# A change to a kernel

A Trainium2 kernel in raw Bass. Each change is traced through the code before it is run; then its result is given, and at the end why.

## The inputs

From the reference program:

~~~python
kernel_name = 'mk_adaln_d1_jaxref_r8_e7e124'
~~~

The reference program's inputs, by name, type and shape:

~~~text
L0_attn_hidden_states: float32 [8, 256, 128]
L0_attn_ln1_g: float32 [128]
L0_attn_ln1_b: float32 [128]
L0_attn_wq: float32 [128, 128]
L0_attn_bq: float32 [128]
L0_attn_wk: float32 [128, 128]
L0_attn_bk: float32 [128]
L0_attn_wv: float32 [128, 128]
L0_attn_bv: float32 [128]
L0_attn_wproj: float32 [128, 128]
L0_attn_bproj: float32 [128]
L0_attn_ln2_g: float32 [128]
L0_attn_ln2_b: float32 [128]
L0_attn_w1: float32 [128, 512]
L0_attn_b1: float32 [512]
L0_attn_w2: float32 [512, 128]
L0_attn_b2: float32 [128]
L0_ffn_Wg: float32 [8, 128, 128]
L0_ffn_Wu: float32 [8, 128, 128]
L0_ffn_Wd: float32 [8, 128, 128]
L0_ffn_Wr: float32 [128, 8]
L0_ffn_temperature: float32 [1]
L0_c: float32 [8, 128]
L0_wmod: float32 [128, 768]
~~~

## The kernel

This version passes the check below. Parts that the changes do not touch are left out, as marked.

~~~python
from contextlib import ExitStack
import concourse.bass as bass
from concourse import mybir
from concourse.alu_op_type import AluOpType as ALU
F32 = mybir.dt.float32
BF16 = mybir.dt.bfloat16
F32R = mybir.dt.float32r
ACT = mybir.ActivationFunctionType
AX_X = mybir.AxisListType.X
P = 128
B, S, D = 8, 256, 128
TPB = S // P
NT = B * TPB
NH, HD = 16, 8
H2 = NH // 2
WIN = 64
PAD = WIN // 4
LINE = S + 2 * PAD
TERMS = 6
DEEP = 3
ROWS = HD * TERMS
MROWS = ROWS + 2
VC = 2 * HD
FF = 4
E = 8
GT = 4
NG = NT // GT
GW = GT * P
LAG = 6
PIECES = 4
EPS = 1e-5
SCALE = float(HD) ** -0.5
CA, SA, GA, GB = range(4)
LN1G, LN1B, BQ, BK, BV, LN2G, LN2B, B1 = range(8)
ZONE_MID = 0.36787944117144233
ZONE_LOW = 0.21231792754821915
ZONE_HIGH = 0.5
EARLY = 5
def build(nc, x, wqkvp, w1, w2, wg, wu, wd, wr, temp, c_t, wmod, cols, rows, ident, alpha, vmask,
          earlier, out):
    ctx = ExitStack()
    def sb(name, shape, dt=F32):
        return ctx.enter_context(nc.sbuf_tensor(name, shape, dt))
    def sem(name):
        return ctx.enter_context(nc.semaphore(name))
    ahead_by = {}
    def counts_from(s, n):
        ahead_by[s.name] = n
        return s
    def after(s, n):
        return (max(n, 0) if isinstance(n, int) else n) + ahead_by.get(s.name, 0)
    def apart(eng):
        eng.sem_inc(waits_met, 1)
    def ds(i, n):
        return slice(i, i + n) if isinstance(i, int) else bass.ds(i, n)
    with ctx:
        wa = sb("wa", [P, 4, D])
        w1s = sb("w1s", [P, FF, P])
# ... lines 59 to 67 left out
        col = sb("col", [P, 7 + FF])
# ... lines 69 to 78 left out
        scb = sb("scb", [P, B, P])
# ... lines 80 to 97 left out
        prob = sb("prob", [P, 2, H2, 2, WIN])
        pvs = sb("pvs", [P, 4, P])
        rsum = sb("rsum", [P, NH, 2])
        fac = sb("fac", [P, NH, 2])
        ctxn = sb("ctxn", [P, 2, 2, D])
        ctxt = sb("ctxt", [P, S])
        xh2 = [sb(f"xh2{i}", [P, GT, D]) for i in range(2)]
        h2t = sb("h2t", [P, NT * P])
        resb = sb("resb", [P, GT, D])
        comb = sb("comb", [P, GT, D])
        rt = [sb(f"rt{i}", [P, NT, E]) for i in range(5)]
        rc = [sb(f"rc{i}", [P, NT, E, E]) for i in range(2)]
        gsign = sb("gsign", [P, B, D])
        rsm = [sb(f"rsm{i}", [P, NT]) for i in range(3)]
        sg = [sb(f"sg{i}", [P, GW]) for i in range(2)]
        acc = sb("acc", [P, GT, D])
        fin = sb("fin", [P, GT, D])
        with ExitStack() as attention:
            vb = [attention.enter_context(nc.sbuf_tensor(f"vb{i}", [P, 2, NH, 2, 2, VC], F32)) for i in range(2)]
            qst = [[attention.enter_context(nc.sbuf_tensor(f"qst{i}{eo}", [P, H2, LINE], BF16)) for eo in range(2)]
                   for i in range(DEEP)]
            kst = [attention.enter_context(nc.sbuf_tensor(f"kst{i}", [P, H2, LINE], BF16)) for i in range(DEEP)]
            parts_of = [attention.enter_context(nc.sbuf_tensor(f"parts{i}", [P, 3, 2, LINE], BF16)) for i in range(2)]
        gt = sb("gt", [P, FF, GW])
        wpart = sb("wpart", [P, 2, E, P], F32R)
        wrest = sb("wrest", [P, 2, E, P], F32R)
        h3part = sb("h3part", [P, NT * P], F32R)
        h3rest = sb("h3rest", [P, NT * P], F32R)
        h3t = sb("h3t", [P, NT * P])
        hh = [sb(f"hh{i}", [P, GW]) for i in range(E)]
        psa, psb = [ctx.enter_context(nc.psum_tensor(f"pair{i}", [P, 2, 512], F32)) for i in range(2)]
        bk = [pair[:, i, :] for pair in (psa, psb) for i in range(2)]
        bk += [ctx.enter_context(nc.psum_tensor(f"bank{i}", [P, 512], F32)) for i in range(4, 8)]
        (psv, pst), (w0b, w1b) = bk[4:6], bk[6:8]
        scr = nc.dram_tensor("stack_scratch", [B, 2, TERMS, P, LINE], BF16, kind="Internal").ap()
        waits_met = sem("waits_met")
        x_first, x_second, x_rest = sem("x_first"), sem("x_second"), sem("x_rest")
        c_loaded, wms_loaded = sem("c_loaded"), sem("wms_loaded")
        small_loaded, wa_loaded = sem("small_loaded"), sem("wa_loaded")
        late_loaded, moe_loaded = sem("late_loaded"), sem("moe_loaded")
# ... lines 138 to 144 left out
        mod_ready = sem("mod_ready")
# ... lines 146 to 156 left out
        v_done, v_ready = sem("v_done"), sem("v_ready")
        a_done, max_done = sem("a_done"), sem("max_done")
        mp_step = sem("mp_step")
        mt_done, mt_ready = sem("mt_done"), sem("mt_ready")
        mrow_ready = [sem(f"mrow_ready{i}") for i in range(2)]
        b_done, exp_done = sem("b_done"), sem("exp_done")
        pv_done = sem("pv_done")
        pvs_ready, pt_done = sem("pvs_ready"), sem("pt_done")
        norm_step = sem("norm_step")
        ctx_done, ctxt_ready = sem("ctx_done"), sem("ctxt_ready")
        proj_done, att_ready = sem("proj_done"), sem("att_ready")
        ln2_step, ln2_root = sem("ln2_step"), sem("ln2_root")
        gate_a_step, gate_b_step = sem("gate_a_step"), sem("gate_b_step")
        xh2_ready = sem("xh2_ready")
        t2_done, h2t_ready = sem("t2_done"), sem("h2t_ready")
        w1_done, gelu_done = sem("w1_done"), sem("gelu_done")
        w2_done = sem("w2_done")
        resb_ready = sem("resb_ready")
        comb_step = sem("comb_step")
        ln3_step, ln3_root = sem("ln3_step"), sem("ln3_root")
        t3_done, h3t_ready = sem("t3_done"), sem("h3t_ready")
        h3rest_ready = sem("h3rest_ready")
        wpart_ready, wrest_ready = sem("wpart_ready"), sem("wrest_ready")
        router_done = sem("router_done")
        rt_step, rt_exp = sem("rt_step"), sem("rt_exp")
        gate_done, up_done = sem("gate_done"), sem("up_done")
        silu_done, hh_ready = sem("silu_done"), sem("hh_ready")
        down_done = sem("down_done")
# ... lines 185 to 188 left out
                 h2t_ready, t2_done]
        for s in ahead:
            counts_from(s, 1)
        counts_from(out_stored, 16)
        def finish(eng, g):
            eng.wait_ge(acc_step, after(acc_step, GT * E * (g + 1)))
            eng.wait_ge(out_stored, after(out_stored, 16 * g))
            gb = modb[:, ds(2 * g, 2), GB:GB + 1, :].broadcast_to([P, 2, TPB, D])
            eng.tensor_tensor(fin[:].rearrange("p (b k) d -> p b k d", b=2),
                              acc[:].rearrange("p (b k) d -> p b k d", b=2), gb, ALU.mult).then_inc(fin_step, 1)
            eng.wait_ge(fin_step, after(fin_step, 2 * g + 1))
            eng.tensor_tensor(fin[:], fin[:], xs[:, ds(GT * g, GT), :], ALU.add).then_inc(fin_step, 1)
        def gate(eng, c, sign, step):
            eng.wait_ge(mod_ready, after(mod_ready, 2 * B))
            g_v = modb[:, :, c, :]
            eng.tensor_scalar(sign, g_v, 0.0, 0.5, ALU.is_ge, ALU.subtract).then_inc(step, 1)
            eng.wait_ge(step, after(step, 1))
            eng.tensor_tensor(g_v, g_v, sign, ALU.mult).then_inc(step, 1)
            eng.wait_ge(step, after(step, 2))
            eng.tensor_scalar(g_v, g_v, 0.125, 4.0, ALU.max, ALU.mult).then_inc(step, 1)
            eng.wait_ge(step, after(step, 3))
            eng.tensor_tensor(g_v, g_v, sign, ALU.mult).then_inc(step, 1)
            eng.wait_ge(step, after(step, 4))
        block = ctx.enter_context(nc.Block())
        def group_normed(b):
            return b - (B - NG + 1) if b >= B - NG + 1 else None
        @block.sync
        def _(sp):
            def write_terms(b, k):
                parts = parts_of[b % 2]
                queries = ((0, 3, parts[:, 0:1, 0, :].broadcast_to([P, 3, LINE])),
                           (3, 2, parts[:, 1:2, 0, :].broadcast_to([P, 2, LINE])),
                           (5, 1, parts[:, 2:3, 0, :]))
                keys = ((0, 3, parts[:, :, 1, :]), (3, 2, parts[:, 0:2, 1, :]), (5, 1, parts[:, 0:1, 1, :]))
                dst = scr[b, k].rearrange("t p n -> p t n")
                for t0, n, src in (queries, keys)[k]:
                    sp.dma_start(dst[:, t0:t0 + n, :], src).then_inc((q_written, k_written)[k][b % 2], 16)
            def write_parts(b):
                sp.wait_ge(parts_step, after(parts_step, 3 * (b + 1)))
                write_terms(b, 0)
                write_terms(b, 1)
            def read_stack(b, k, stack, written, ready):
                sp.wait_ge(written[b % 2], after(written[b % 2], 48 * (b // 2 + 1)))
                rows_of = scr[b, k].rearrange("t (d h) n -> (t d) h n", h=NH)
                for r in range(2):
                    sp.dma_start(stack[64 * r:64 * r + ROWS], rows_of[:, H2 * r:H2 * r + H2, :]).then_inc(ready, 16)
            def read_stacks(b):
                n = b % DEEP
                if b >= DEEP:
                    sp.wait_ge(b_done, after(b_done, 8 * (b - DEEP + 1)))
                read_stack(b, 0, qst[n][0], q_written, stack_ready[n])
                read_stack(b, 1, kst[n], k_written, stack_ready[n])
            def write_mrow(b, hf):
                sp.wait_ge(mt_ready, after(mt_ready, 2 * b + hf + 1))
                for par in range(2):
                    r, at = 64 * par + ROWS, 16 * par
                    sp.dma_start(qst[b % DEEP][hf][r:r + 2, :, 32 * hf:32 * hf + S],
                                 mt[hf][at:at + 16, :]
                                 ).then_inc(mrow_ready[hf], 16)
# ... lines 248 to 256 left out
            sp.dma_start(wa[:], wqkvp.rearrange("p (c d) -> p c d", c=4)).then_inc(wa_loaded, 16)
            sp.dma_start(xs[:, 2 * TPB:NT], x_v[:, 2 * TPB:NT]).then_inc(x_rest, 16)
            sp.wait_ge(warm_ready, after(warm_ready, 1))
            for n in range(DEEP):
# ... lines 261 to 277 left out
            def load_late():
                for dst, src in ((w1s, w1.rearrange("p (c d) -> p c d", c=FF)),
                                 (w2s, w2.rearrange("p (c d) -> p c d", c=FF))):
                    sp.dma_start(dst[:], src).then_inc(late_loaded, 16)
            def load_moe():
                for dst, src in ((wgs, wg.rearrange("p (e i) -> p e i", e=E)),
                                 (wus, wu.rearrange("p (e i) -> p e i", e=E)),
                                 (wds, wd.rearrange("p (e d) -> p e d", e=E)), (wrs, wr),
                                 (temps, temp.rearrange("(o n) -> o n", o=1).broadcast_to([P, 1])),
                                 (earl, earlier.rearrange("o e f -> o e f").broadcast_to([P, E, E]))):
                    sp.dma_start(dst[:], src).then_inc(moe_loaded, 16)
            def step(b):
                if b + 2 < B:
                    read_stacks(b + 2)
                if b + 1 < B:
                    write_mrow(b + 1, 0)
                if b + 3 < B:
                    write_parts(b + 3)
                if b + 1 < B:
                    write_mrow(b + 1, 1)
                if b == B - 3:
                    load_late()
                elif b == B - 2:
                    load_moe()
# ... lines 302 to 310 left out
        def _(pe):
            def keep_busy(n):
                for _ in range(n):
                    pe.matmul(psv[:, S:2 * S], ones[:, 0:P], ones[:], start=True, stop=True)
            def modulation(b, bank):
                pe.wait_ge(scb_ready, after(scb_ready, 1 if b < 2 else 2))
                pe.matmul(bank[:], scb[:, b, :], wms[:, 0:4, :], start=True, stop=True).then_inc(mod_done, 1)
            def transpose_x(b):
                pe.wait_ge(ln_dve, after(ln_dve, 14 * (b + 1)))
                for k in range(TPB):
                    m = pe.transpose(w0b[:, k * P:(k + 1) * P], x1h[:, k, :], idf[:])
                m.then_inc(xt_done, 1)
            def project_qk(b):
                n = b % 2
                pe.wait_ge(x1t_ready, after(x1t_ready, 2 * (b + 1)))
                pe.matmul(w0b[:, 0:LINE], wa[:, 0, :], x1t[n][:], start=True, stop=True)
                pe.matmul(w1b[:, 0:LINE], wa[:, 1, :], x1t[n][:], start=True, stop=True
                          ).then_inc(qk_done, 1)
            def project_v(b, eo):
                n = b % 2
                pe.wait_ge(x1v_ready, after(x1v_ready, b + 1))
                for sel in range(2):
                    j, at = 2 * eo + sel, 32 * eo + P * sel
                    m = pe.matmul(w0b[:, j * P:(j + 1) * P], x1v[n][:, at:at + P], wa[:, 2, :],
                                  start=True, stop=True)
                m.then_inc(v_done, 1)
            def spans(eo, sel):
                return [(half, 32 * (4 * sel + 2 * half + eo)) for half in range(2)]
# ... lines 339 to 368 left out
            def transpose_m(b, hf):
                pe.wait_ge(mp_step, after(mp_step, 4 * b + 2 * hf + 2))
                pe.wait_ge(norm_step, after(norm_step, 3 * (2 * b + hf - 2)))
                for sel in range(2):
                    m = pe.transpose(pst[0:32, 64 * sel:64 * sel + 64].bitcast(BF16),
                                     mp[:, sel].rearrange("p a c h -> p (a c h)"), idb[:])
                m.then_inc(mt_done, 1)
# ... lines 376 to 390 left out
            def turn_sums(b, eo):
                pe.wait_ge(pvs_ready, after(pvs_ready, 2 * b + eo + 1))
                pe.wait_ge(norm_step, after(norm_step, 3 * (2 * b + eo)))
                pe.wait_ge(mt_ready, after(mt_ready, min(2 * b + eo + 3, 2 * B)))
                for k in range(4):
                    m = pe.transpose(pst[:, k * P:(k + 1) * P], pvs[:, k, :], idf[:])
                m.then_inc(pt_done, 1)
            def gather_context(b):
                pe.wait_ge(norm_step, after(norm_step, 6 * (b + 1)))
                for eo in range(2):
                    for half in range(2):
                        at = 32 * eo + WIN * half
                        dst = w1b[:, at:at + 2 * P].rearrange("p (s q) -> p s q", s=2)[:, :, 0:WIN]
                        m = pe.matmul(dst, ctxn[:, eo, half, :], idf[:], start=(eo == half == 0), stop=True,
                                      skip_group_check=True)
                m.then_inc(ctx_done, 1)
            def project_out(b):
                pe.wait_ge(ctxt_ready, after(ctxt_ready, b + 1))
                for k in range(TPB):
                    m = pe.matmul(w1b[:, k * P:(k + 1) * P], ctxt[:, k * P:(k + 1) * P], wa[:, 3, :],
                                  start=True, stop=True)
                m.then_inc(proj_done, 1)
            def turn_tokens(g):
                pe.wait_ge(xh2_ready, after(xh2_ready, g + 1))
                if g < 2:
                    pe.wait_ge(max_done, after(max_done, 4 * B))
                else:
                    pe.wait_ge(h2t_ready, after(h2t_ready, g - 1))
                for k in range(GT):
                    m = pe.transpose(bk[g % 2][:, k * P:(k + 1) * P], xh2[g % 2][:, k, :], idf[:])
                m.then_inc(t2_done, 1)
            def first(g, c):
                pe.wait_ge(h2t_ready, after(h2t_ready, g + 1))
                if g:
                    pe.wait_ge(gelu_done, after(gelu_done, FF * (g - 1) + c + 1))
                elif c < 2:
                    pe.wait_ge(exp_done, after(exp_done, 4 * B))
                elif c == 2:
                    pe.wait_ge(norm_step, after(norm_step, 6 * B))
                pe.matmul(bk[2 + c][:], w1s[:, c, :], h2t[:, GW * g:GW * (g + 1)], start=True, stop=True
                          ).then_inc(w1_done, 1)
            for s in ahead:
                pe.sem_inc(s, 1)
            pe.sem_inc(out_stored, 16)
            pe.wait_ge(warm_ready, after(warm_ready, 1))
            keep_busy(18)
            pe.wait_ge(wms_loaded, after(wms_loaded, 16))
            modulation(0, bk[0])
            modulation(1, bk[1])
            pe.wait_ge(sc_step, after(sc_step, 3))
            for j in range(2):
                m = pe.matmul(w0b[:, B * j:B * j + B], wms[:, 4 + j, :], sce[:, 3, :], start=True, stop=True)
            m.then_inc(modt_done, 1)
# ... lines 444 to 452 left out
            modulation(5, bk[5])
            pe.wait_ge(mod_ready, after(mod_ready, 4))
            modulation(6, bk[0])
            modulation(7, bk[1])
            pe.wait_ge(qk_ready, after(qk_ready, 4))
            transpose_x(1)
            pe.wait_ge(mod_ready, after(mod_ready, 10))
            keep_busy(5)
            project_qk(1)
# ... lines 462 to 468 left out
            keep_busy(8)
            pe.wait_ge(mod_ready, after(mod_ready, 2 * B))
            scores_a(0, 0)
            project_qk(2)
# ... lines 473 to 542 left out
            def second(g, c):
                if c == 0 and g:
                    pe.wait_ge(comb_step, after(comb_step, 3 * g - 2))
                pe.wait_ge(gelu_done, after(gelu_done, FF * g + c + 1))
                for k in range(GT):
                    m = pe.matmul(bk[6][:, k * P:(k + 1) * P], gt[:, c, k * P:(k + 1) * P], w2s[:, c, :],
                                  start=(c == 0 and k == 0), stop=(c == FF - 1), skip_group_check=True)
                m.then_inc(w2_done, 1)
            def turn_normed(g, bank):
                pe.wait_ge(ln3_step, after(ln3_step, 13 * (g + 1)))
                if g < 2:
                    pe.wait_ge(h2t_ready, after(h2t_ready, NG))
                for k in range(GT):
                    m = pe.transpose(bank[:, k * P:(k + 1) * P], xh2[g % 2][:, k, :], idf[:])
                m.then_inc(t3_done, 1)
            def router(g):
                pe.wait_ge(h3t_ready, after(h3t_ready, 4 * (g + 1)))
                if g == 0:
                    pe.wait_ge(moe_loaded, after(moe_loaded, 96))
                for k in range(GT):
                    t = GT * g + k
                    m = pe.matmul(bk[7][:, E * t:E * t + E], h3t[:, t * P:(t + 1) * P], wrs[:], start=True, stop=True)
                m.then_inc(router_done, 1)
            def by_parts(bank, w, g, e):
                tokens, tokens_rest = h3part[:, ds(GW * g, GW)], h3rest[:, ds(GW * g, GW)]
                pe.matmul(bank[:], wpart[:, w, e, :], tokens_rest, start=True, stop=False)
                pe.matmul(bank[:], wrest[:, w, e, :], tokens, start=False, stop=False)
                return pe.matmul(bank[:], wpart[:, w, e, :], tokens, start=False, stop=True)
            def gate_up(g, e):
                u = E * g + e
                if e == 0:
                    pe.wait_ge(h3rest_ready, after(h3rest_ready, g + 1))
                pe.wait_ge(silu_done, after(silu_done, u - 1))
                by_parts(bk[e % 2], 0, g, e).then_inc(gate_done, 1)
                pe.wait_ge(hh_ready, after(hh_ready, u - 1))
                by_parts(bk[2 + e % 2], 1, g, e).then_inc(up_done, 1)
            def down(u, e):
                pe.wait_ge(hh_ready, after(hh_ready, u + 1))
                pe.wait_ge(acc_step, after(acc_step, GT * (u - 1)))
                for k in range(GT):
                    m = pe.matmul(bk[4 + e % 2][:, k * P:(k + 1) * P], hh[e][:, k * P:(k + 1) * P], wds[:, e, :],
                                  start=True, stop=True)
                m.then_inc(down_done, 1)
# ... lines 586 to 614 left out
        def _(act):
            def copy_mod(b, bank):
                act.wait_ge(mod_done, after(mod_done, b + 1))
                act.activation(modb[:, ds(b, 1), CA, :], bank[:, 0:D], ACT.Identity, bias=1.0).then_inc(mod_ready, 1)
                act.activation(modb[:, ds(b, 1), SA:, :], bank[:, D:4 * D], ACT.Copy).then_inc(mod_ready, 1)
            def copy_xt(b):
                n = b % 2
                act.wait_ge(xt_done, after(xt_done, b + 1))
                act.wait_ge(qk_done, after(qk_done, b - 1))
                act.wait_ge(x1v_ready, after(x1v_ready, b - 1))
                act.activation(x1t[n][:, PAD:PAD + S], w0b[:, 0:S], ACT.Identity, bias=col[:, LN1B:LN1B + 1],
                               scale=col[:, LN1G:LN1G + 1]).then_inc(x1t_ready, 1)
                ends = w0b[:, 0:2 * (S - PAD)].rearrange("p (a c) -> p a c", a=2)[:, :, 0:PAD]
                pads = x1t[n][:].rearrange("p (a c) -> p a c", a=2)
                act.activation(pads[:, 0, 0:PAD], ends[:, 0, :], ACT.Identity, bias=col[:, LN1B:LN1B + 1],
                               scale=col[:, LN1G:LN1G + 1])
                act.activation(pads[:, 1, LINE // 2 - PAD:], ends[:, 1, :], ACT.Identity,
                               bias=col[:, LN1B:LN1B + 1], scale=col[:, LN1G:LN1G + 1]).then_inc(x1t_ready, 1)
            def copy_qk(b):
                act.wait_ge(qk_done, after(qk_done, b + 1))
# ... lines 635 to 646 left out
            def copy_v(b):
                n = b % 2
                act.wait_ge(v_done, after(v_done, 2 * (b + 1)))
                act.wait_ge(pv_done, after(pv_done, 4 * (b - 1)))
                for eo in range(2):
                    for half in range(2):
                        p = slice(WIN * half, WIN * half + WIN)
                        src = w0b[p, 2 * P * eo:2 * P * (eo + 1)].rearrange("p (s h d) -> p s h d", s=2, d=HD)
                        dst = vb[n][p, eo, :, :, half, 0:HD].rearrange("p h s d -> p s h d")
                        act.activation(dst, src, ACT.Copy).then_inc(v_ready, 1)
            def exp(b, pair):
                act.wait_ge(b_done, after(b_done, 8 * b + 2 * pair + 2))
                act.wait_ge(pv_done, after(pv_done, 4 * b + pair - 1))
                act.activation(prob[:, :, :, pair % 2, :], psb[:].rearrange("p a (h q) -> p a h q", h=H2),
                               ACT.Exp).then_inc(exp_done, 1)
            def copy_ctxt(b):
                act.wait_ge(ctx_done, after(ctx_done, b + 1))
                act.wait_ge(proj_done, after(proj_done, b))
                act.activation(ctxt[:], w1b[:, PAD:PAD + S], ACT.Identity, bias=col[:, BV:BV + 1]
                               ).then_inc(ctxt_ready, 1)
            def copy_pv(b, eo):
                act.wait_ge(pv_done, after(pv_done, 4 * b + 2 * eo + 2))
                act.wait_ge(pt_done, after(pt_done, 2 * b + eo))
                act.activation(pvs[:], psv[:].rearrange("p (k q) -> p k q", q=P), ACT.Copy).then_inc(pvs_ready, 1)
            def copy_h2t(g):
                act.wait_ge(t2_done, after(t2_done, g + 1))
                act.activation(h2t[:, GW * g:GW * (g + 1)], bk[g % 2][:], ACT.Identity,
                               bias=col[:, LN2B:LN2B + 1], scale=col[:, LN2G:LN2G + 1]).then_inc(h2t_ready, 1)
            act.wait_ge(c_loaded, after(c_loaded, 16))
            act.activation(sce[:, 0, :], cts[:], ACT.Exp, scale=-1.0).then_inc(sc_exp, 1)
            copy_mod(0, bk[0])
            copy_mod(1, bk[1])
            act.wait_ge(modt_done, after(modt_done, 1))
            act.activation(modt[:, 0, :], w0b[:, 0:B], ACT.Copy).then_inc(modt_ready, 1)
            act.activation(modt[:, 1, :], w0b[:, B:2 * B], ACT.Identity, bias=1.0).then_inc(modt_ready, 1)
            copy_mod(2, bk[2])
            copy_mod(3, bk[3])
            act.wait_ge(small_loaded, after(small_loaded, 80))
            act.wait_ge(consts, after(consts, 2))
# ... lines 686 to 697 left out
            def step(b):
                ahead, prep, later = b + 1 < B, b + 3 < B, b + 4 < B
                exp(b, 0)
                if b == 0:
                    copy_xt(3)
                elif prep:
                    copy_qk(b + 3)
                if not ahead:
                    copy_h2t(0)
                exp(b, 1)
                if b == 0:
                    copy_qk(3)
                if b:
                    copy_ctxt(b - 1)
                copy_pv(b, 0)
                exp(b, 2)
                if ahead:
                    copy_v(b + 1)
                else:
                    copy_h2t(1)
                exp(b, 3)
                if later:
                    copy_xt(b + 4)
                if not ahead:
                    copy_h2t(2)
                copy_pv(b, 1)
            for b in range(B):
                step(b)
            def copy_h3t(g, bank):
                act.wait_ge(t3_done, after(t3_done, g + 1))
                for j in range(2):
                    b = 2 * g + j
                    for dst in (h3t[:, S * b:S * (b + 1)], h3part[:, S * b:S * (b + 1)]):
                        act.activation(dst, bank[:, S * j:S * (j + 1)], ACT.Identity, bias=modt[:, 0, b:b + 1],
                                       scale=modt[:, 1, b:b + 1]).then_inc(h3t_ready, 1)
            def weight_part(i):
                w, e = i % 2, E // 2 * (i // 2)
                act.activation(wpart[:, w, e:e + E // 2, :], (wgs, wus)[w][:, e:e + E // 2, :],
                               ACT.Copy).then_inc(wpart_ready, 1)
            def silu(u, e):
                act.wait_ge(gate_done, after(gate_done, u + 1))
                act.wait_ge(hh_ready, after(hh_ready, u - 1))
                act.activation(sg[e % 2][:], bk[e % 2][:], ACT.Silu).then_inc(silu_done, 1)
            for g in range(NG):
                for c in range(FF):
                    if g == 0 and c == 2:
                        copy_ctxt(B - 1)
                    act.wait_ge(w1_done, after(w1_done, FF * g + c + 1))
                    act.wait_ge(w2_done, after(w2_done, FF * (g - 1) + c + 1))
                    act.activation(gt[:, c, :], bk[2 + c][:], ACT.Gelu, bias=col[:, B1 + c:B1 + c + 1]
                                   ).then_inc(gelu_done, 1)
# ... lines 749 to 757 left out
                if g == 2:
                    copy_h3t(0, bk[0])
            def routing_exps(part, j):
                tiles = slice(*ROUTED[part])
                act.wait_ge(rt_step, after(rt_step, RT_ALL * part + (RT_DIST if j else 1)))
                for dst, factor in ((2, -1.0 / 0.1), (3, -1.0 / 0.3)) if j else ((1, -1.0),):
                    act.activation(rt[dst][:, tiles], rt[0][:, tiles], ACT.Exp, scale=factor).then_inc(rt_exp, 1)
            routing_exps(0, 0)
            routing_exps(0, 1)
# ... lines 767 to 782 left out
        def _(pool):
            def root(dst, src, n, s):
                pool.tensor_tensor(dst, src, mhalf[:, 0:n], ALU.pow).then_inc(s, 1)
            def two(ap):
                return ap.rearrange("p (o d) -> p o d", o=1).broadcast_to([P, TPB, D])
            def first_root_x(b):
                pool.wait_ge(ln_dve, after(ln_dve, 14 * b + 5))
                root(rs[:, 0:TPB], ve[:, 0:TPB], TPB, ln_pool)
            def norm_x(b):
                if b < EARLY:
                    pool.wait_ge(early_norm, after(early_norm, 2 * (b + 1)))
                    pool.sem_inc(ln_pool, 2)
                else:
                    pool.wait_ge(ln_dve, after(ln_dve, 14 * b + 7))
                    pool.wait_ge(mod_ready, after(mod_ready, 2 * (b + 1)))
                    pool.tensor_tensor(h1[:], xh[:], modb[:, ds(b, 1), CA, :].broadcast_to([P, TPB, D]), ALU.mult
                                       ).then_inc(ln_pool, 1)
                    pool.wait_ge(ln_pool, after(ln_pool, 5 * b + 2))
                    pool.tensor_tensor(h1[:], h1[:], modb[:, ds(b, 1), SA, :].broadcast_to([P, TPB, D]), ALU.add
                                       ).then_inc(ln_pool, 1)
                    pool.wait_ge(ln_pool, after(ln_pool, 5 * b + 3))
                pool.tensor_tensor(res[:, ds(TPB * b, TPB), :], h1[:], two(row[:, 0, :]), ALU.add
                                   ).then_inc(ln_pool, 1)
            def second_root_x(b):
                pool.wait_ge(ln_dve, after(ln_dve, 14 * b + 12))
                root(rs[:, 0:TPB], ve[:, 0:TPB], TPB, ln_pool)
            def root_tokens(g):
                pool.wait_ge(ln2_step, after(ln2_step, 9 * (g + 1)))
                root(rs[:, 0:GT], ve[:, 0:GT], GT, ln2_root)
            def copy_x1v(b):
                n = b % 2
                pool.wait_ge(x1t_ready, after(x1t_ready, 2 * (b + 1)))
                pool.wait_ge(v_done, after(v_done, 2 * (b - 1)))
                pool.tensor_copy(x1v[n][:, PAD:PAD + S], x1t[n][:, PAD:PAD + S]).then_inc(x1v_ready, 1)
            def cut_m(b, hf):
                pool.wait_ge(max_done, after(max_done, 4 * b + 2 * hf + 2))
                pool.wait_ge(mt_done, after(mt_done, 2 * b + hf))
                src = nm[:, 4 * hf:4 * hf + 4, :].rearrange("p (a s) h -> p s a h", a=2)
                high, low = mp[:, :, :, 0], mp[:, :, :, 1]
                pool.tensor_copy(high, src).then_inc(mp_step, 1)
                pool.wait_ge(mp_step, after(mp_step, 4 * b + 2 * hf + 1))
                pool.tensor_tensor(low, src, high, ALU.subtract).then_inc(mp_step, 1)
            pool.memset(ones[:], 1.0).then_inc(warm_ready, 1)
            pool.memset(mhalf[:], -0.5).then_inc(consts_pool, 1)
# ... lines 827 to 841 left out
            copy_x1v(1)
            first_root_x(3)
            cut_m(0, 0)
            norm_x(3)
            second_root_x(3)
            cut_m(0, 1)
            def bias_residual(g):
                if g == 0:
                    pool.wait_ge(att_ready, after(att_ready, 2))
                pool.wait_ge(comb_step, after(comb_step, 3 * g - 2))
                pool.tensor_tensor(resb[:], res[:, GT * g:GT * (g + 1), :],
                                   row[:, 1:2, :].broadcast_to([P, GT, D]), ALU.add).then_inc(resb_ready, 1)
            def step(b):
                group = group_normed(b)
                if b + 2 < B:
                    copy_x1v(b + 2)
                if b + 1 < B:
                    cut_m(b + 1, 0)
                if b == 0:
                    first_root_x(4)
                    norm_x(4)
                if b + 4 < B:
                    second_root_x(b + 4)
                if group is not None:
                    root_tokens(group)
                if b + 1 < B:
                    cut_m(b + 1, 1)
                else:
                    bias_residual(0)
                    gate(pool, GB, gsign[:], gate_b_step)
                if b + 5 < B:
                    first_root_x(b + 5)
                    norm_x(b + 5)
            for b in range(B):
                step(b)
            def token_rest(g):
                pool.wait_ge(h3t_ready, after(h3t_ready, 4 * (g + 1)))
                tokens = slice(GW * g, GW * (g + 1))
                pool.tensor_tensor(h3rest[:, tokens], h3t[:, tokens], h3part[:, tokens].bitcast(F32), ALU.subtract
                                   ).then_inc(h3rest_ready, 1)
            def weight_rest(i):
                w, e = i % 2, E // 2 * (i // 2)
                pool.wait_ge(wpart_ready, after(wpart_ready, i + 1))
                pool.tensor_tensor(wrest[:, w, e:e + E // 2, :], (wgs, wus)[w][:, e:e + E // 2, :],
                                   wpart[:, w, e:e + E // 2, :].bitcast(F32), ALU.subtract).then_inc(wrest_ready, 1)
            def root_normed(g):
                pool.wait_ge(ln3_step, after(ln3_step, 13 * g + 9))
                root(rs[:, 0:GT], ve[:, 0:GT], GT, ln3_root)
            def normed(g):
                pool.wait_ge(ln3_step, after(ln3_step, 13 * (g + 1)))
            root_tokens(NG - 1)
            pool.wait_ge(xh2_ready, after(xh2_ready, NG))
            weight_rest(0)
            bias_residual(1)
            root_normed(0)
            normed(0)
            weight_rest(1)
            bias_residual(2)
            weight_rest(2)
            root_normed(1)
            normed(1)
            weight_rest(3)
            bias_residual(3)
            token_rest(0)
            root_normed(2)
            normed(2)
            pool.wait_ge(hh_ready, after(hh_ready, 3))
            token_rest(1)
            root_normed(3)
            normed(3)
            token_rest(2)
            token_rest(3)
            with pool.Fori(0, NG - 1) as g:
                finish(pool, g)
        @block.vector
        def _(dve):
            def stats(src_of, s, base, n, st_, mv_, ve_):
                for k in range(n):
                    dve.bn_stats(st_[:, k, :], src_of(k)).then_inc(s, 1)
                dve.wait_ge(s, after(s, base + n))
                for k in range(n):
                    dve.bn_aggr(mv_[:, k, :], st_[:, k, :]).then_inc(s, 1)
                dve.wait_ge(s, after(s, base + 2 * n))
                dve.tensor_scalar(ve_, mv_[:, 0:n, 1], EPS, None, ALU.add).then_inc(s, 1)
            def standard(dst, src, mean, r):
                return dve.tensor_scalar(dst, src, mean, r, ALU.subtract, ALU.mult)
            def ln_a(b):
                stats(lambda k: xs[:, ds(TPB * b + k, 1), :], ln_dve, 14 * b, TPB, st, mv, ve[:, 0:TPB])
            def ln_b(b):
                dve.wait_ge(ln_pool, after(ln_pool, 5 * b + 1))
                for k in range(TPB):
                    standard(xh[:, k, :], xs[:, ds(TPB * b + k, 1), :], mv[:, k, 0:1], rs[:, k:k + 1]
                             ).then_inc(ln_dve, 1)
            def norm_early(b):
                dve.wait_ge(ln_dve, after(ln_dve, 14 * b + 7))
                dve.wait_ge(mod_ready, after(mod_ready, 2 * (b + 1)))
                dve.wait_ge(ln_pool, after(ln_pool, 5 * b - 1))
                dve.tensor_tensor(h1[:], xh[:], modb[:, b:b + 1, CA, :].broadcast_to([P, TPB, D]), ALU.mult
                                  ).then_inc(early_norm, 1)
                dve.wait_ge(early_norm, after(early_norm, 2 * b + 1))
                dve.tensor_tensor(h1[:], h1[:], modb[:, b:b + 1, SA, :].broadcast_to([P, TPB, D]), ALU.add
                                  ).then_inc(early_norm, 1)
            def ln_c(b):
                if b < EARLY:
                    dve.wait_ge(early_norm, after(early_norm, 2 * (b + 1)))
                else:
                    dve.wait_ge(ln_dve, after(ln_dve, 14 * b + 7))
                    dve.wait_ge(ln_pool, after(ln_pool, 5 * b + 3))
                stats(lambda k: h1[:, k, :], ln_dve, 14 * b + 7, TPB, st, mv, ve[:, 0:TPB])
            def ln_d(b):
                dve.wait_ge(ln_pool, after(ln_pool, 5 * b + 5))
                dve.wait_ge(xt_done, after(xt_done, b))
                for k in range(TPB):
                    standard(x1h[:, k, :], h1[:, k, :], mv[:, k, 0:1], rs[:, k:k + 1]).then_inc(ln_dve, 1)
            def spread_sc(b0, n):
                dve.tensor_copy(scb[:, b0:b0 + n, :],
                                sce[:, 3, b0:b0 + n].rearrange("p (b o) -> p b o", o=1).broadcast_to([P, n, P])
                                ).then_inc(scb_ready, 1)
            def cut_qk(b, half):
                parts = parts_of[b % 2]
                if half == 0:
                    dve.wait_ge(qk_ready, after(qk_ready, 4 * (b + 1)))
                    dve.tensor_tensor(qkr[:], qk[:], parts[:, 0], ALU.subtract).then_inc(parts_step, 1)
                else:
                    dve.wait_ge(parts_step, after(parts_step, 3 * b + 1))
                    dve.tensor_copy(parts[:, 1], qkr[:]).then_inc(parts_step, 1)
                    dve.wait_ge(parts_step, after(parts_step, 3 * b + 2))
                    dve.tensor_tensor(parts[:, 2], qkr[:], parts[:, 1], ALU.subtract).then_inc(parts_step, 1)
            def cut_first(k, step):
                parts = parts_of[0]
                dve.wait_ge(qk_ready, after(qk_ready, 2 if k else 4))
                dve.tensor_tensor(qkr[:, k, :], qk[:, k, :], parts[:, 0, k, :], ALU.subtract).then_inc(step, 1)
                dve.wait_ge(step, after(step, 1))
                dve.tensor_copy(parts[:, 1, k, :], qkr[:, k, :]).then_inc(step, 1)
                dve.wait_ge(step, after(step, 2))
                dve.tensor_tensor(parts[:, 2, k, :], qkr[:, k, :], parts[:, 1, k, :], ALU.subtract).then_inc(step, 1)
            def maxima(b, pair):
                dve.wait_ge(a_done, after(a_done, 8 * b + 2 * pair + 2))
                eo, sel = pair // 2, pair % 2
                dve.wait_ge(mp_step, after(mp_step, 4 * (b - 1) + 2 * eo + 2))
                groups = nm[:, 4 * eo:4 * eo + 4, :].rearrange("p (a s) h -> p a s h", a=2)[:, :, sel, :]
                dve.tensor_reduce(groups, psa[:].rearrange("p a (h k) -> p a h k", h=H2), AX_X, ALU.max,
                                  negate=True).then_inc(max_done, 1)
            def copy_odd(b):
                n = b % DEEP
                dve.wait_ge(stack_ready[n], after(stack_ready[n], 64 * (b // DEEP + 1)))
                dve.tensor_copy(qst[n][1][0:64 + ROWS], qst[n][0][0:64 + ROWS]).then_inc(odd_ready[n], 1)
            def copy_mt(b, hf):
                dve.wait_ge(mt_done, after(mt_done, 2 * b + hf + 1))
                dve.wait_ge(mrow_ready[hf], after(mrow_ready[hf], 32 * b))
                dve.tensor_copy(mt[hf][:], pst[0:32, 0:128].bitcast(BF16)).then_inc(mt_ready, 1)
            def normalise(b, eo):
                dve.wait_ge(pt_done, after(pt_done, 2 * b + eo + 1))
                base = 6 * b + 3 * eo
                sums = pst[:].rearrange("p (h f v) -> p h f v", h=NH, v=VC)
                dve.wait_ge(norm_step, after(norm_step, base))
                dve.reciprocal(rsum[:], sums[:, :, :, HD]).then_inc(norm_step, 1)
                dve.wait_ge(norm_step, after(norm_step, base + 1))
                dve.tensor_tensor(fac[:], rsum[:], alph[:, eo:eo + 1, :].broadcast_to([P, NH, 2]), ALU.mult
                                  ).then_inc(norm_step, 1)
                dve.wait_ge(norm_step, after(norm_step, base + 2))
                dve.wait_ge(ctx_done, after(ctx_done, b))
                dst = ctxn[:, eo, :, :].rearrange("p f (h d) -> p h f d", d=HD)
                f = fac[:].rearrange("p h (f o) -> p h f o", o=1)
                dve.tensor_tensor(dst, sums[:, :, :, 0:HD], f.broadcast_to([P, NH, 2, HD]), ALU.mult
                                  ).then_inc(norm_step, 1)
            def attention_out(b):
                dve.wait_ge(proj_done, after(proj_done, b + 1))
                dve.wait_ge(ln_pool, after(ln_pool, 5 * b + 4))
                tiles = res[:, ds(TPB * b, TPB), :]
                dve.tensor_tensor(tiles, w1b[:, 0:S].rearrange("p (k d) -> p k d", k=TPB), tiles, ALU.add
                                  ).then_inc(att_ready, 1)
            def ln2_stats(g):
                dve.wait_ge(att_ready, after(att_ready, 2 * (g + 1)))
                stats(lambda k: res[:, GT * g + k, :], ln2_step, 9 * g, GT, st, mv, ve[:, 0:GT])
            def normed_tokens(g):
                dve.wait_ge(ln2_root, after(ln2_root, g + 1))
                dve.wait_ge(t2_done, after(t2_done, g - 1))
                for k in range(GT):
                    t = GT * g + k
                    m = standard(xh2[g % 2][:, k, :], res[:, t, :], mv[:, k, 0:1], rs[:, k:k + 1])
                m.then_inc(xh2_ready, 1)
# ... lines 1024 to 1096 left out
            def step(b):
                ahead, prep, group = b + 1 < B, b + 3 < B, group_normed(b)
                if ahead:
                    maxima(b + 1, 0)
                if b == 1:
                    ln_b(5)
                normalise(b - 1, 1)
                if ahead:
                    maxima(b + 1, 1)
                if ahead:
                    copy_odd(b + 1)
                if b + 4 < B:
                    ln_c(b + 4)
                if prep:
                    cut_qk(b + 3, 0)
                if group is not None:
                    ln2_stats(group)
                if ahead:
                    copy_mt(b + 1, 0)
                if b + 4 < B:
                    ln_d(b + 4)
                if ahead:
                    maxima(b + 1, 2)
                else:
                    normed_tokens(group)
                normalise(b, 0)
                if ahead:
                    maxima(b + 1, 3)
                if b + 5 < B:
                    ln_a(b + 5)
                if prep:
                    cut_qk(b + 3, 1)
                attention_out(b - 1)
                if group is not None and ahead:
                    normed_tokens(group)
                if ahead:
                    copy_mt(b + 1, 1)
                if b + 5 < B:
                    ln_b(b + 5)
            first_step()
            for b in range(1, B):
                step(b)
            normalise(B - 1, 1)
            gate(dve, GA, rc[0][:].rearrange("p t e f -> p (t e f)").rearrange("p (b d) -> p b d", b=B), gate_a_step)
            attention_out(B - 1)
            ln2_stats(NG - 1)
            normed_tokens(NG - 1)
            def combine(g):
                dve.wait_ge(w2_done, after(w2_done, FF * (g + 1)))
                dve.wait_ge(resb_ready, after(resb_ready, g + 1))
                tiles = xs[:, GT * g:GT * (g + 1), :]
                dve.tensor_tensor(comb[:], bk[6][:].rearrange("p (k d) -> p k d", k=GT), resb[:], ALU.add
                                  ).then_inc(comb_step, 1)
                dve.wait_ge(comb_step, after(comb_step, 3 * g + 1))
                ga = modb[:, 2 * g:2 * g + 2, GA:GA + 1, :].broadcast_to([P, 2, TPB, D])
                comb_v = comb[:].rearrange("p (b k) d -> p b k d", b=2)
                dve.tensor_tensor(comb_v, comb_v, ga, ALU.mult).then_inc(comb_step, 1)
                dve.wait_ge(comb_step, after(comb_step, 3 * g + 2))
                dve.tensor_tensor(tiles, tiles, comb[:], ALU.add).then_inc(comb_step, 1)
                dve.wait_ge(comb_step, after(comb_step, 3 * g + 3))
            def ln3_stats(g):
                stats(lambda k: xs[:, GT * g + k, :], ln3_step, 13 * g, GT, st, mv, ve[:, 0:GT])
# ... lines 1159 to 1169 left out
            def product(u, e):
                dve.wait_ge(silu_done, after(silu_done, u + 1))
                dve.wait_ge(up_done, after(up_done, u + 1))
                dve.wait_ge(down_done, after(down_done, u - E + 1))
                dve.tensor_tensor(hh[e][:], sg[e % 2][:], bk[2 + e % 2][:], ALU.mult).then_inc(hh_ready, 1)
            def per_token(t, shape):
                return t.rearrange("p (t o) -> p t o", o=1).broadcast_to(shape)
            def route(part, step):
                t0, t1 = ROUTED[part]
                z, ex, wz, fb, inh = [t[:, t0:t1] for t in rt]
# ... lines 1180 to 1182 left out
                by_e, by_pair = [P, t1 - t0, E], [P, t1 - t0, E, E]
                dve.wait_ge(rt_step, after(rt_step, RT_ALL * part + step - 1))
                if step == 1:
                    dve.wait_ge(router_done, after(router_done, -(-t1 // GT)))
                    logits = bk[7][:, E * t0:E * t1].rearrange("p (t e) -> p t e", e=E)
                    m = dve.tensor_scalar(z, logits, rtemp[:], None, ALU.mult)
                elif step == 2:
                    dve.wait_ge(rt_exp, after(rt_exp, 3 * part + 1))
                    m = dve.tensor_scalar(ex, ex, 1.0, None, ALU.add)
                elif step == 3:
# ... lines 1193 to 1202 left out
                elif step == 8:
                    dve.wait_ge(rt_exp, after(rt_exp, 3 * part + 3))
                    m = dve.tensor_tensor(wz, wz, ex, ALU.mult)
                elif step == 9:
# ... lines 1207 to 1298 left out
def downs_after(u):
    first = E * (NG - 1)
    if u < first:
        return range(u - LAG, u - LAG + 1) if u >= LAG else range(0)
    done = [first - LAG + n for n in CATCH_UP]
    return range(done[u - first], done[u - first + 1])
CATCH_UP = (0, 1, 3, 4, 6, 7, 9, 11, LAG + E)
ROUTED = ((0, NT // 2), (NT // 2, NT))
RT_DIST = 6
RT_ALL = 27
FIRST_ROUTING = (9, 10, 11, 12, 13, 15, 20, 24)
SECOND_ROUTING = {13: range(1, 2), 14: range(2, 5), 15: range(5, 8), 16: range(8, 11), 17: range(11, 13),
                  18: range(13, 16), 19: range(16, 20), 20: range(20, 24), 21: range(24, 28)}
def kernel(**inputs):
# ... lines 1313 to 1350 left out
    args = [nc.dram_tensor(k, v.shape, mybir.dt.from_np(v.dtype), kind="ExternalInput").ap()
            for k, v in arrays.items()]
    args.append(nc.dram_tensor("out_x", (B, S, D), F32, kind="ExternalOutput").ap())
# ... lines 1354 to 1356 left out
~~~

## The check

Each version is built for the chip and then run in the instruction-level simulator with its race detector on. The run must end, and the outputs must be finite and agree with the reference within bounds. A version can fail by a data race, a semaphore race, a deadlock, NaN or inf, wrong values, a read of memory that it has not written, or a refusal by the build. The simulator fills memory that was never written with NaN and refuses most reads of bytes that still belong to an earlier tile. The race detector takes semaphore waits and drains, with what follows from them, as order. Queue order serves between TensorE's matmuls and transposes, except in the row-tile case below; on another engine it does not order a compute instruction's write after an earlier compute instruction's read, whatever the distance. It also counts as data races, when nothing orders them, two engines on one PSUM bank and 32-partition quadrant, reads included; two matmuls from different row tiles of one tiling mode into one bank and quadrant; and two Pool instructions in which different Q7 cores both read or both write the same 16 partitions, the cores being counted from each operand's start partition. A wait on an engine's compute instruction covers its earlier compute instructions. Most reads of SBUF or PSUM bytes last written under another tensor's name are refused, padding included.

## Change 1, to the kernel above

~~~diff
--- before.py
+++ after.py
@@ -107,11 +107,14 @@
         comb = sb("comb", [P, GT, D])
         rt = [sb(f"rt{i}", [P, NT, E]) for i in range(5)]
         rc = [sb(f"rc{i}", [P, NT, E, E]) for i in range(2)]
-        gsign = sb("gsign", [P, B, D])
         rsm = [sb(f"rsm{i}", [P, NT]) for i in range(3)]
         sg = [sb(f"sg{i}", [P, GW]) for i in range(2)]
         acc = sb("acc", [P, GT, D])
         fin = sb("fin", [P, GT, D])
+        w1part = sb("w1part", [P, FF, P], F32R)
+        w1rest = sb("w1rest", [P, FF, P], F32R)
+        h2part = sb("h2part", [P, NT * P], F32R)
+        h2rest = sb("h2rest", [P, NT * P], F32R)
         with ExitStack() as attention:
             vb = [attention.enter_context(nc.sbuf_tensor(f"vb{i}", [P, 2, NH, 2, 2, VC], F32)) for i in range(2)]
             qst = [[attention.enter_context(nc.sbuf_tensor(f"qst{i}{eo}", [P, H2, LINE], BF16)) for eo in range(2)]
@@ -169,6 +172,7 @@
         gate_a_step, gate_b_step = sem("gate_a_step"), sem("gate_b_step")
         xh2_ready = sem("xh2_ready")
         t2_done, h2t_ready = sem("t2_done"), sem("h2t_ready")
+        w1part_ready, w1rest_ready, h2rest_ready = sem("w1part_ready"), sem("w1rest_ready"), sem("h2rest_ready")
         w1_done, gelu_done = sem("w1_done"), sem("gelu_done")
         w2_done = sem("w2_done")
         resb_ready = sem("resb_ready")
@@ -198,17 +202,16 @@
                               acc[:].rearrange("p (b k) d -> p b k d", b=2), gb, ALU.mult).then_inc(fin_step, 1)
             eng.wait_ge(fin_step, after(fin_step, 2 * g + 1))
             eng.tensor_tensor(fin[:], fin[:], xs[:, ds(GT * g, GT), :], ALU.add).then_inc(fin_step, 1)
-        def gate(eng, c, sign, step):
-            eng.wait_ge(mod_ready, after(mod_ready, 2 * B))
+        def gate_part(eng, c, sign, step, part):
+            eng.wait_ge(step, after(step, part))
             g_v = modb[:, :, c, :]
-            eng.tensor_scalar(sign, g_v, 0.0, 0.5, ALU.is_ge, ALU.subtract).then_inc(step, 1)
-            eng.wait_ge(step, after(step, 1))
-            eng.tensor_tensor(g_v, g_v, sign, ALU.mult).then_inc(step, 1)
-            eng.wait_ge(step, after(step, 2))
-            eng.tensor_scalar(g_v, g_v, 0.125, 4.0, ALU.max, ALU.mult).then_inc(step, 1)
-            eng.wait_ge(step, after(step, 3))
-            eng.tensor_tensor(g_v, g_v, sign, ALU.mult).then_inc(step, 1)
-            eng.wait_ge(step, after(step, 4))
+            if part == 0:
+                eng.wait_ge(mod_ready, after(mod_ready, 2 * B))
+                eng.tensor_scalar(sign, g_v, 0.0, 0.5, ALU.is_ge, ALU.subtract).then_inc(step, 1)
+            elif part == 2:
+                eng.tensor_scalar(g_v, g_v, 0.125, 4.0, ALU.max, ALU.mult).then_inc(step, 1)
+            else:
+                eng.tensor_tensor(g_v, g_v, sign, ALU.mult).then_inc(step, 1)
         block = ctx.enter_context(nc.Block())
         def group_normed(b):
             return b - (B - NG + 1) if b >= B - NG + 1 else None
@@ -420,15 +423,18 @@
                     m = pe.transpose(bk[g % 2][:, k * P:(k + 1) * P], xh2[g % 2][:, k, :], idf[:])
                 m.then_inc(t2_done, 1)
             def first(g, c):
-                pe.wait_ge(h2t_ready, after(h2t_ready, g + 1))
+                pe.wait_ge(w1rest_ready, after(w1rest_ready, 1))
+                pe.wait_ge(h2rest_ready, after(h2rest_ready, g + 1))
                 if g:
                     pe.wait_ge(gelu_done, after(gelu_done, FF * (g - 1) + c + 1))
                 elif c < 2:
                     pe.wait_ge(exp_done, after(exp_done, 4 * B))
                 elif c == 2:
                     pe.wait_ge(norm_step, after(norm_step, 6 * B))
-                pe.matmul(bk[2 + c][:], w1s[:, c, :], h2t[:, GW * g:GW * (g + 1)], start=True, stop=True
-                          ).then_inc(w1_done, 1)
+                tokens, tokens_rest = h2part[:, GW * g:GW * (g + 1)], h2rest[:, GW * g:GW * (g + 1)]
+                pe.matmul(bk[2 + c][:], w1part[:, c, :], tokens_rest, start=True, stop=False)
+                pe.matmul(bk[2 + c][:], w1rest[:, c, :], tokens, start=False, stop=False)
+                pe.matmul(bk[2 + c][:], w1part[:, c, :], tokens, start=False, stop=True).then_inc(w1_done, 1)
             for s in ahead:
                 pe.sem_inc(s, 1)
             pe.sem_inc(out_stored, 16)
@@ -670,7 +676,10 @@
                 act.activation(pvs[:], psv[:].rearrange("p (k q) -> p k q", q=P), ACT.Copy).then_inc(pvs_ready, 1)
             def copy_h2t(g):
                 act.wait_ge(t2_done, after(t2_done, g + 1))
-                act.activation(h2t[:, GW * g:GW * (g + 1)], bk[g % 2][:], ACT.Identity,
+                tokens = slice(GW * g, GW * (g + 1))
+                act.activation(h2t[:, tokens], bk[g % 2][:], ACT.Identity,
+                               bias=col[:, LN2B:LN2B + 1], scale=col[:, LN2G:LN2G + 1])
+                act.activation(h2part[:, tokens], bk[g % 2][:], ACT.Identity,
                                bias=col[:, LN2B:LN2B + 1], scale=col[:, LN2G:LN2G + 1]).then_inc(h2t_ready, 1)
             act.wait_ge(c_loaded, after(c_loaded, 16))
             act.activation(sce[:, 0, :], cts[:], ACT.Exp, scale=-1.0).then_inc(sc_exp, 1)
@@ -716,6 +725,9 @@
                 else:
                     copy_h2t(1)
                 exp(b, 3)
+                if b == B - 2:
+                    act.wait_ge(late_loaded, after(late_loaded, 32))
+                    act.activation(w1part[:], w1s[:], ACT.Copy).then_inc(w1part_ready, 1)
                 if later:
                     copy_xt(b + 4)
                 if not ahead:
@@ -851,6 +863,11 @@
                 pool.wait_ge(comb_step, after(comb_step, 3 * g - 2))
                 pool.tensor_tensor(resb[:], res[:, GT * g:GT * (g + 1), :],
                                    row[:, 1:2, :].broadcast_to([P, GT, D]), ALU.add).then_inc(resb_ready, 1)
+            def normed_rest(g):
+                pool.wait_ge(h2t_ready, after(h2t_ready, g + 1))
+                tokens = slice(GW * g, GW * (g + 1))
+                pool.tensor_tensor(h2rest[:, tokens], h2t[:, tokens], h2part[:, tokens].bitcast(F32), ALU.subtract
+                                   ).then_inc(h2rest_ready, 1)
             def step(b):
                 group = group_normed(b)
                 if b + 2 < B:
@@ -868,7 +885,12 @@
                     cut_m(b + 1, 1)
                 else:
                     bias_residual(0)
-                    gate(pool, GB, gsign[:], gate_b_step)
+                    pool.wait_ge(w1part_ready, after(w1part_ready, 1))
+                    pool.tensor_tensor(w1rest[:], w1s[:], w1part[:].bitcast(F32), ALU.subtract).then_inc(w1rest_ready, 1)
+                    for g in range(NG - 1):
+                        normed_rest(g)
+                if 3 <= b < 7:
+                    gate_part(pool, GB, scb[:], gate_b_step, b - 3)
                 if b + 5 < B:
                     first_root_x(b + 5)
                     norm_x(b + 5)
@@ -893,6 +915,7 @@
             pool.wait_ge(xh2_ready, after(xh2_ready, NG))
             weight_rest(0)
             bias_residual(1)
+            normed_rest(NG - 1)
             root_normed(0)
             normed(0)
             weight_rest(1)
@@ -911,6 +934,7 @@
             normed(3)
             token_rest(2)
             token_rest(3)
+            pool.wait_ge(gate_b_step, after(gate_b_step, 4))
             with pool.Fori(0, NG - 1) as g:
                 finish(pool, g)
         @block.vector
@@ -1137,7 +1161,10 @@
             for b in range(1, B):
                 step(b)
             normalise(B - 1, 1)
-            gate(dve, GA, rc[0][:].rearrange("p t e f -> p (t e f)").rearrange("p (b d) -> p b d", b=B), gate_a_step)
+            gate_sign = rc[0][:].rearrange("p t e f -> p (t e f)").rearrange("p (b d) -> p b d", b=B)
+            for part in range(4):
+                gate_part(dve, GA, gate_sign, gate_a_step, part)
+            dve.wait_ge(gate_a_step, after(gate_a_step, 4))
             attention_out(B - 1)
             ln2_stats(NG - 1)
             normed_tokens(NG - 1)
~~~

### Trace

**1. The diff, hunk by hunk.**
- Allocation: `gsign` (4 KiB a partition) goes. `w1part` and `w1rest` (2 KiB each) and `h2part` and `h2rest` (8 KiB each) come, all F32R and all allocated before the `attention` scope.
- Semaphores `w1part_ready`, `w1rest_ready` and `h2rest_ready` are added.
- `gate` becomes `gate_part`, one instruction per call, with its wait in front.
- `first` waits on `w1rest_ready` and `h2rest_ready` and issues three F32R matmuls into `bk[2 + c]`.
- `copy_h2t` writes `h2t` and `h2part`; only the second write increments `h2t_ready`.
- ACT `step(6)` writes `w1part` from `w1s`.
- Pool: `normed_rest` is new, and step 7 makes `w1rest` and the rests of groups 0 to 2. GB gate parts run in steps 3 to 6 with `scb` as the sign buffer. `normed_rest(3)` runs after `bias_residual(1)`, and a gate wait stands before the `Fori`.
- DVE: the GA gate is unrolled as four parts plus a closing wait.

**2. Space.** Growth is 20 − 4 = 16 KiB. The known large tensors, with the shared 64 KiB tail, come to roughly 170 KiB before the change, and the Trainium skill gives about 208 KiB usable. The omitted allocations (59 to 67, 69 to 78, 80 to 97) prevent an exact total. The margin looks thin, and this stays open as a risk. The overlay of attention tensors and the later `gt`, `wpart` and so on keeps its relative offsets, because the new tensors stand before both. So `w1part`, written in step 6 while attention is live, does not alias `vb`, `qst` or `kst`.

**3. Does reusing `scb` collide with PE reads?** `modulation` reads `scb[:, b, :]`. Part 0 waits `mod_ready` ≥ 16, which needs the copies of modulation 7, and these wait `mod_done`. The matmul increments therefore precede the Pool write, and DVE's `spread_sc` precedes the matmuls through `scb_ready`. The shape [P, 8, 128] equals that of `modb[:, :, c, :]`. No later printed line reads `scb`.

**4. Gate parts on Pool.** At b = 3, part 0 waits `gate_b_step` ≥ 0 and writes the sign. At b = 4, part 1 waits ≥ 1 and multiplies g_v in place. At b = 5, part 2 waits ≥ 2; at b = 6, part 3 waits ≥ 3. Each read after write, and each write after read, has a wait on the previous part. Neighbouring `norm_x` reads CA and SA columns only, disjoint from GB. `finish` reads GB after `pool.wait_ge(gate_b_step, after(gate_b_step, 4))`. A last-group finish on another engine is in omitted lines; the gate now ends earlier in the Pool stream than before, so any wait on a Pool instruction that followed the old gate still covers it.

**5. The DVE gate.** Parts 0 to 3 wait 0, 1, 2 and 3, then the closing wait is 4. The operations and order equal the removed function, with the same `rc[0]` view.

**6. `w1part`: is `w1s` loaded, and can ACT block?** ACT waits `late_loaded` ≥ 32, and `load_late` issues two DMAs of 16 each, so only the full count meets it. SP issues them at its step 5, after `write_mrow(6, 1)`, which waits `mt_ready` 14. DVE supplies that in its step 5 from maxima of b = 6, whose q/k come from ACT step 3. Nothing there needs ACT beyond the new wait in step 6. Closed by `if b == B - 3: load_late()`.

**7. Pool step 7, walked for deadlock.** `root_tokens(2)` runs first, then `bias_residual(0)` (`att_ready` 2, long met), then `w1part_ready` 1 from ACT step 6. `normed_rest(0)`, (1) and (2) wait `h2t_ready` 1, 2 and 3 (plus one ahead). ACT step 7 makes these after exp(7,0), exp(7,2) and exp(7,3).
Does any need a later Pool instruction? `copy_h2t(2)` needs `turn_tokens(2)`, which needs `xh2_ready` 3, so `ln2_root` 3, and that is the `root_tokens(2)` already issued. `attention_out` needs `ln_pool` from `norm_x`, finished earlier. `first(0, 0)` needs `h2rest_ready` 1, which comes before Pool waits for groups 1 and 2. The path from `first(0, 0)` and `first(0, 1)` to gelu, `copy_ctxt(7)`, `attention_out(7)` and `ln2_stats(3)` then feeds `root_tokens(3)`. No cycle.

**8. `normed_rest(3)`: could it wait on something that waits on it?** In front stand `weight_rest(0)` and `bias_residual(1)`. The latter waits `comb_step` 1, so `second(0, *)`, whose own waits are for group 0 only. `weight_rest(0)` needs ACT's `weight_part(0)`, placed in lines left out. In the passing code Pool reaches `root_normed(0)` only past `weight_rest(0)`, and `copy_h3t(0, bk[0])`, issued at g == 2, depends on `root_normed(0)` through `ln3_step` and `t3_done`. So `weight_part(0)` is already ahead of it, hence ahead of the group-3 gelus that `first(3, *)` feeds.
`h2t_ready` 4 must likewise precede `copy_h3t(0)`, because `turn_normed(0)` waits `after(h2t_ready, NG)`.
The new edge is `root_normed(0)` after `copy_h2t(3)`. That copy rests on `turn_tokens(3)`: `xh2_ready` 4 and `h2t_ready` 2, both from work before DVE's combine phase. The gelus of groups up to 2 need rests 1 to 3 and `second(1, 0)` needs `comb_step` 1, all independent of `root_normed(0)`. The exact PE place of `turn_tokens(3)` is omitted; no printed wait forms a loop.

**9. PSUM.** Banks `bk[2]` to `bk[5]`: the waits on `gelu_done`, `exp_done` and `norm_step` still precede the first matmul. The flags start True, False, False form one group in one bank, of full K, so queue order serves. Only the third increments `w1_done`, and the Trainium skill states that matmuls complete in program order, so gelu reads a finished sum. `bk[g % 2]` is read twice by `copy_h2t`; `turn_tokens` and `turn_normed` wait the second read's increment, which covers the first.

**10. New data reads.** `normed_rest` reads both `h2t` and `h2part`: the increment on the second ACT write covers the unincremented first. `w1rest` reads `w1part` after `w1part_ready`, and its `w1s` read is ordered through ACT's `late_loaded` wait. PE reads `h2part` and `w1part` through `h2rest_ready` and `w1rest_ready`, whose Pool producers waited on ACT. Every slice is written once, under its own name. All Pool operands are SBUF, start at partition 0 and match the form of `token_rest`.

**11. Semaphores.** Each new one has one incrementing engine and monotone values: `w1part_ready` 1, `w1rest_ready` 1, `h2rest_ready` 1 to 4. None gets the ahead increment, and `after` adds zero for them. No other increment can meet a wait.

**12. Values.** `first` sits upstream of the router. Dropping only rest × rest is a second-order term, the same split that `by_parts` uses for the experts. Dimensions match the old product: stationary 128 × 128, moving 128 × 512. The error should stay near fp32 rounding; some sensitivity at routing thresholds remains.

**13. Weighing.** No data race, semaphore race or cycle was found. The riskiest new access is PE reading `h2rest` and `h2part`, closed by `pe.wait_ge(h2rest_ready, after(h2rest_ready, g + 1))`. Remaining doubts are the uncounted space and routing sensitivity. The forecast is a pass.

Verdict before the run: it passes the check (chance of passing: 77 in 100).

### Result

The version passed the check.

## Why change 1 passed

A near version failed with a data race:

~~~text
RaceCondition: Single-core race (core 0)
WRITE(w1part) without proper synchronization with prior op WRITE(vb1) which is Activation instruction #150, but this WRITE is only synchronized with Activation instructions through #149.
Prior Instruction I-4484 : ACT Activation wait:S[pv_done]>=25 out=[dt.float32@vb1_set:[[2048, 64], [32, 2], [64, 16], [1, 8]]] in=[dt.float32@bank6_set:[[512, 64], [1, 256]], 0, 1, 0] func=ActivationFunctionType.Copy  update:S[v_ready]++1
[cut]
~~~

From that version to this one:

~~~diff
--- before.py
+++ after.py
@@ -112,4 +112,8 @@
         acc = sb("acc", [P, GT, D])
         fin = sb("fin", [P, GT, D])
+        w1part = sb("w1part", [P, FF, P], F32R)
+        w1rest = sb("w1rest", [P, FF, P], F32R)
+        h2part = sb("h2part", [P, NT * P], F32R)
+        h2rest = sb("h2rest", [P, NT * P], F32R)
         with ExitStack() as attention:
             vb = [attention.enter_context(nc.sbuf_tensor(f"vb{i}", [P, 2, NH, 2, 2, VC], F32)) for i in range(2)]
@@ -119,8 +123,4 @@
             parts_of = [attention.enter_context(nc.sbuf_tensor(f"parts{i}", [P, 3, 2, LINE], BF16)) for i in range(2)]
         gt = sb("gt", [P, FF, GW])
-        w1part = sb("w1part", [P, FF, P], F32R)
-        w1rest = sb("w1rest", [P, FF, P], F32R)
-        h2part = sb("h2part", [P, NT * P], F32R)
-        h2rest = sb("h2rest", [P, NT * P], F32R)
         wpart = sb("wpart", [P, 2, E, P], F32R)
         wrest = sb("wrest", [P, 2, E, P], F32R)
~~~

`w1part` is written early. ACT fills it in its step 6, right after `exp(b, 3)` at `if b == B - 2:`, while the attention buffers are still in use. What keeps this right is where it is allocated: `w1part = sb("w1part", [P, FF, P], F32R)` stands before `with ExitStack() as attention:`, so it has bytes of its own.

In the near version the four new tensors stood after `gt`, in bytes the attention scope had given back. `vb0` and `vb1` are 8 KiB a partition each and `gt` is 8 KiB, so `w1part` fell on the start of `vb1`. The message names that pair: the write of `w1part` against I-4484, a write of `vb1`. Its `S[pv_done]>=25` fits `copy_v(7)`: 4 * 6 plus 1 ahead, issued in the same ACT step.

Both are ACT instructions, and the message says the later one is synchronized only through #149, not #150. The deciding rule is the check's: queue order on ACT does not order them. A wait alone would not save the data, since `vb1` holds batch 7's values, which the following step likely reads (the lines that read `vb` are left out); no run shown tests such a version.

`gt` and `wpart` may share those bytes: their printed writes come after the attention steps, and the race detector found no missing wait there in the passing run.

On a chip. No chip run of this version is shown, and a pass in the simulator leaves that open.

The trace in hindsight. The forecast was right. Step 2 decided it: the new tensors stand before the attention scope, so `w1part` does not alias `vb`, `qst` or `kst`. The near version's message confirms that this was the danger.

The sums recount: 20 − 4 = 16 KiB growth, a 64 KiB tail, `mt_ready` 14, `comb_step` 1.

Step 2 could not total the space, and step 8 left the place of `turn_tokens(3)` and of `weight_part(0)` to omitted lines; step 4 did so for the last finish. The pass settles for the check the open doubts about space, deadlock and routing sensitivity.

To carry over. When a tensor is given an earlier first write, check whether its allocation reuses bytes of a scope closed in the source but still in use by instructions at that point, and whether a wait, not queue order on ACT, separates the two.
